# A change to a kernel

A Trainium2 kernel in raw Bass. Each change is traced through the code before it is run; then its result is given, and at the end why.

## The inputs

From the reference program:

~~~python
kernel_name = 'mk_decoder_postln_d1_seqx_r8_1b9ce9'
~~~

The reference program's inputs, by name, type and shape:

~~~text
x: float32 [32, 64, 512]
ctx_4096: float32 [32, 64, 512]
mask_BxSxS2_ff1: float32 [32, 64, 64]
L0_attn_Wq: float32 [512, 512]
L0_attn_bq: float32 [512]
L0_attn_Wk: float32 [512, 512]
L0_attn_bk: float32 [512]
L0_attn_Wv: float32 [512, 512]
L0_attn_bv: float32 [512]
L0_attn_Wo: float32 [512, 512]
L0_attn_bo: float32 [512]
L0_xattn_wq: float32 [512, 4096]
L0_xattn_wk: float32 [512, 1024]
L0_xattn_wv: float32 [512, 1024]
L0_xattn_wo: float32 [4096, 512]
L0_ffn_gate_w: float32 [16, 512]
L0_ffn_bias: float32 [16]
L0_ffn_Wg: float32 [16, 256, 512]
L0_ffn_Wu: float32 [16, 256, 512]
L0_ffn_Wd: float32 [16, 512, 256]
L0_ffn_Sg: float32 [256, 512]
L0_ffn_Su: float32 [256, 512]
L0_ffn_Sd: float32 [512, 256]
~~~

## The kernel

This version passes the check below. Parts that the changes do not touch are left out, as marked.

~~~python
import concourse.bass as bass
from concourse import mybir
from contextlib import ExitStack
F32, F16, BF16, U32 = mybir.dt.float32, mybir.dt.float16, mybir.dt.bfloat16, mybir.dt.uint32
ALU, ACT, AX = mybir.AluOpType, mybir.ActivationFunctionType, mybir.AxisListType
B, S, D = 32, 64, 512
T = B * S
P = 128
NT = T // P
TQ = 4
NQ = NT // TQ
QT = TQ * P
KD = D // P
# ... lines 14 to 17 left out
NE, TOPK, FI = 16, 4, 256
IB = FI // P
ST = P
PICKS = T * TOPK
NTILES = 79
assert NTILES >= (PICKS + NE * (ST - 1)) // ST
# ... lines 24 to 29 stand in the diff
BIG = 3.0e38
ROUND = 1.5 * 2.0 ** 23
ROOT = float(0x5F3759DF)
class Timeline:
    def __init__(self, sem, body, rounds, post=(), steps=NQ):
        self.sem, self.body, self.rounds, self.post, self.steps = sem, list(body), rounds, list(post), steps
        self.index = {k: n for n, k in enumerate(self.body)}
        self.post_index = {k: n for n, k in enumerate(self.post)}
        assert len(self.index) == len(self.body)
        self.cursor = 0
    def start(self, eng):
        eng.sem_inc(self.sem, len(self.body))
    def mark(self, instruction, name, step, also=()):
        order = self.post if step.i is None else self.body
        for n in (name, *also):
            key = n if step.i is None else (step.q, n)
            assert order[self.cursor] == key, (order[self.cursor], key)
            self.cursor = (self.cursor + 1) % len(order)
        instruction.then_inc(self.sem, 1 + len(also))
    def value(self, name, step, back=0):
        n = len(self.body)
        if step.i is None:
            if back == 0:
                return (self.rounds + 1) * n + self.post_index[name] + 1
            return self.rounds * n + self.index[(self.steps - back, name)] + 1
        q = step.q - back
        if q >= 0:
            return step.i * n + n + self.index[(q, name)] + 1
        return step.i * n + self.index[(q + self.steps, name)] + 1
# ... lines 59 to 61 left out
def events(per_step, extra=(), steps=NQ):
    out = []
    for q in range(steps):
        for name in per_step:
            out.append((q, name))
            for qq, after, names in extra:
                if qq == q and after == name:
                    out += [(q, x) for x in names]
# ... lines 70 to 76 stand in the diff
            return where.enter_context(nc.sbuf_tensor(name, shape, dt))
        def sem(name):
            return top.enter_context(nc.semaphore(name))
        bank = [top.enter_context(nc.psum_tensor(f"bank{n}", [P, 512], F32)) for n in range(8)]
        acc = sb("acc", [P, NT, D])
        xhl = sb("xhl", [P, 2, KD, T], F16)
        xh, xl = xhl[:, 0, :, :], xhl[:, 1, :, :]
# ... lines 84 to 92 left out
        FRONT, OUTW = KD * (GQ + 2) * HD2, GQ * D
# ... lines 94 to 100 left out
        def met(eng):
            eng.sem_inc(s_met, 1)
# ... lines 103 to 107 left out
        def chained(eng, s):
            n = [0]
            def chain(m):
                n[0] += 1
                m.then_inc(s, 1)
                eng.wait_ge(s, n[0])
            return chain
        class NormSteps:
            def __init__(self, tag, dve, act, pool, pe):
                self.now = Step(None, 0)
                self.DV, self.AC, self.PO, self.PE = (Timeline(sem(f"{tag}_{n}"), [], 0, order) for n, order in
                                                      (("dve", dve), ("act", act), ("pool", pool), ("pe", pe)))
            def wait(self, eng, timeline, name):
                eng.wait_ge(timeline.sem, timeline.value(name, self.now))
# ... lines 122 to 129 left out
            def root(self, act, c, n):
                rows = slice(c * TQ, (c + n) * TQ)
                self.wait(act, self.DV, f"ag{c + n - 1}")
                self.AC.mark(act.activation(rstd[:, rows, :], mv[:, rows, 1:2], ACT.Sqrt, bias=eps[:, :]), f"sq{c}", self.now)
            def inverse(self, dve, c, n):
                rows = slice(c * TQ, (c + n) * TQ)
# ... lines 136 to 140 left out
            def guess(self, dve, c):
                rows = slice(c * TQ, c * TQ + TQ)
                self.wait(dve, self.DV, f"ag{c}")
# ... lines 144 to 147 left out
            def inverse_root(self, pool, c):
                rows = slice(c * TQ, c * TQ + TQ)
                y, v, t = rstd[:, rows, :], var[:, rows, :], shift[:, rows, :]
                self.wait(pool, self.DV, f"gu{c}")
                for n in range(3):
                    for k, (out_, a_, b_) in enumerate(((t, y, y), (t, t, v), (t, t, None), (y, y, t))):
# ... lines 154 to 158 left out
                        self.wait(pool, self.PO, f"rt{c}.{n}.{k}")
# ... lines 160 to 217 left out
        def self_attention(prefetch_ctx, next_front, next_out, next_keys, next_values, ln):
            NG, FW = H1 // HG, 3 * P
            VW = HD1 + 1
            with ExitStack() as ctx:
                def b(name, shape, dt=F32):
                    return sb("sa_" + name, shape, dt, ctx)
# ... lines 224 to 236 left out
                at = b("at", [P, TQ, P])
                oh, ol = b("oh", [P, QT], F16), b("ol", [P, QT], F16)
                rows_h, rows_l = b("rows_h", [P, TQ, D], F16), b("rows_l", [P, TQ, D], F16)
                lower, upper = slice(0, KD * FW), slice(KD * FW, FRONT)
# ... lines 241 to 245 left out
                SB, PTB, PVB = [bank[2], bank[3]], [bank[4], bank[5]], [bank[6], bank[7]]
# ... lines 247 to 249 left out
                PE = Timeline(sem("sa_pe"), events(["k", "pt0", "pt1", "q", "pt2", "pt3", "s0", "s1", "pv0", "pv1", "oT", "v",
                                                    "s2", "s3", "w0", "w1", "w2", "w3"]), NG,
                              ["pt0", "pt1", "pt2", "pt3", "pv0", "pv1", "oT", "w0", "w1", "w2", "w3"])
                AC = Timeline(sem("sa_act"), events(["kh", "pe0", "pe1", "ke", "ko", "qh", "pe2", "pe3", "ex0", "oh", "vh", "ex1",
                                                     "vb", "ex2", "ex3"], [(3, "pe3", ["wfh"]), (3, "vh", ["wvh"]), (0, "ex3", ["woh"])]), NG,
                              ["pe0", "pe1", "pe2", "pe3", "oh"])
                DV = Timeline(sem("sa_dve"), events(["kl", "pl0", "pl1", "ql", "pl2", "pl3", "mx0", "sb0", "mx1", "rc0", "no0", "rc1", "no1",
# ... lines 257 to 259 left out
                PO = Timeline(sem("sa_pool"), events(["vb"]), NG)
                freed = {"k": ("w1", 1), "q": ("w0", 1), "v": ("kl", 0)}
                block = ctx.enter_context(nc.Block())
                def gbank(pe, name, st):
                    event, back = freed[name]
                    pe.wait_ge(DV.sem, DV.value(event, st, back))
# ... lines 266 to 276 left out
                def _(sp):
                    def front_weights(g):
                        for n, w in enumerate((wkT, wqT, wvT)):
                            sp.dma_start(raw_f[:, :, n * P:(n + 1) * P],
                                         w.rearrange("(k p) n -> p k n", p=P)[:, :, bass.ds(g * P, P)]).then_inc(s_rf, 16)
                    for h in range(2):
                        sp.dma_start(stage[0][:, 2 * h:2 * h + 2, :],
                                     xT.rearrange("(k p) t -> p k t", p=P)[:, 2 * h:2 * h + 2, 0:QT]).then_inc(s_st[h], 16)
# ... lines 285 to 291 left out
                    for i in range(NG - 1):
# ... lines 293 to 295 left out
                        sp.dma_start(raw_o, woT[bass.ds((i + 1) * P, P), :]).then_inc(s_ro, 16)
# ... lines 297 to 308 left out
                def _(pool):
# ... lines 310 to 325 left out
                    def rows_in(n):
                        rows = x.rearrange("(t p) d -> p t d", p=P)[:, n * TQ:(n + 1) * TQ, :]
# ... lines 328 to 392 left out
                def _(act):
# ... lines 394 to 422 left out
                    def step(i, q, last=False):
# ... lines 424 to 475 left out
                def _(dve):
# ... lines 477 to 493 left out
                    def back_norm(st, h):
                        sums = PVB[h][:, 0:16 * VW].rearrange("p (a d) -> p a d", d=VW)
# ... lines 496 to 521 left out
                    def step(i, q, last=False):
# ... lines 523 to 591 left out
                def _(pe):
# ... lines 593 to 664 left out
                    def step(i, q, last=False):
                        st = Step(i, q)
                        if q:
                            pe.wait_ge(s_xq, q)
                        def values(ts):
                            for t in ts:
                                tok = slice(q * QT + t * P, q * QT + (t + 1) * P)
                                mm = three_pass(pe, home["v"][:, t * P:(t + 1) * P],
                                                [(xh[:, k, tok], xl[:, k, tok], wf_h[:, k, 2 * P:3 * P], wf_l[:, k, 2 * P:3 * P])
                                                 for k in range(KD)])
                            return mm
                        feature_major("k", st, 0)
                        back_p(st, (0, 1))
                        feature_major("q", st, P)
                        back_p(st, (2, 3))
                        gbank(pe, "v", st)
                        values((0, 1))
                        pe.wait_ge(AC.sem, AC.value("ko", st))
                        pe.wait_ge(DV.sem, DV.value("ql", st))
                        if q == 0:
                            pe.wait_ge(s_mask, 1)
                        scores(st, (0, 1))
                        back_pv(st, 0)
                        back_pv(st, 1)
                        values((2,))
                        back_turn(st)
                        PE.mark(values((3,)), "v", st)
                        scores(st, (2, 3))
                        back_out(st)
# ... lines 694 to 711 left out
        def cross_attention(cs, sn, s_cn, s_ro, PE, ln, after, xs_rows):
            NG = HKV
            FW = GQ * HD2 + 2 * HD2
            with ExitStack() as ctx:
                def b(name, shape, dt=F32):
                    return sb("xa_" + name, shape, dt, ctx)
# ... lines 718 to 721 left out
                xs = [b(f"xs_{r}", [P, QT]) for r in range(3)]
# ... lines 723 to 725 left out
                zero, s_zero, s_zeros = b("zero", [P, D]), sem("xa_zero"), sem("xa_zeros")
                rows_h, rows_l = (z.bitcast(F16).rearrange("p (t n) -> p t n", t=TQ)
# ... lines 728 to 737 left out
                SB, PTB, PVB = [bank[2], bank[3]], [bank[4], bank[5]], [bank[6], bank[7], bank[4], bank[5]]
# ... lines 739 to 742 left out
                AC = Timeline(sem("xa_act"), events(["r0", "r1", "h0", "r2", "pe0", "pe1", "h1", "r3", "h2", "r4", "hi0", "hi1",
# ... lines 744 to 746 left out
                DV = Timeline(sem("xa_dve"), events(["cm0", "cm1", "l0", "cm2", "pl0", "pl1", "l1", "cm3", "l2",
# ... lines 748 to 751 left out
                PO = Timeline(sem("xa_pool"), events([f"{n}{r}" for r in range(NR) for n in ("sm", "ra")] + ["nm"]), NG)
# ... lines 753 to 759 left out
                def gbank(pe, name, st):
                    event, back = freed[name]
                    pe.wait_ge(DV.sem, DV.value(event, st, 1 if st.i is None and name in ("w0", "w1") else back))
                    return home[name]
                @block.sync
                def _(sp):
                    def front_weights(g):
                        c = 0
                        for w, n in ((xwq, GQ * HD2), (xwk, HD2), (xwv, HD2)):
                            sp.dma_start(raw_f[:, :, c:c + n],
                                         w.rearrange("(k p) n -> p k n", p=P)[:, :, bass.ds(g * n, n)]).then_inc(s_rf, 16)
# ... lines 771 to 779 left out
                    def store_chunk(i, q):
                        for half, buffer in enumerate((chunk_h, chunk_l)):
                            c = half * EW + (q % 2) * CH
                            sp.dma_start(ews[expert_rows(i, q), c:c + CH], buffer[:, :]).then_inc(s_cw, 16)
# ... lines 784 to 787 left out
                    for i in range(NG):
# ... lines 789 to 792 left out
                        for q in range(NQ):
                            if q == 1:
# ... lines 795 to 798 left out
                                else:
                                    sp.dma_start(blocks(raw_out, IB)(D), sd.rearrange("(k p) n -> p k n", p=P)).then_inc(s_ro, 16)
                            sp.wait_ge(DV.sem, DV.value("cl", Step(i, q)))
                            met(sp)
                            store_chunk(i, q)
# ... lines 804 to 810 stand in the diff
                        after.wait(sp, after.PO, f"lo{c}.3")
# ... lines 812 to 818 stand in the diff
                    sp.wait_ge(s_cw, 32 * (NG * NQ + 1))
                def front_part(i):
                    return [z[:, 0:KD * (FW if i < NG - 1 else 2 * FI)] for z in (raw_front, front_h, front_l)]
# ... lines 822 to 828 left out
                def _(pool):
# ... lines 830 to 832 left out
                    def step(i, q, first=False):
                        st = Step(i, q)
                        early = (i, q) == (NG - 1, NQ - 1)
                        if early:
                            for t in (0, 1):
                                after.rows_on_pool(pool, 0, t, rows_h, rows_l)
                        for r in range(NR):
                            pool.wait_ge(AC.sem, AC.value(f"r{r}", st))
                            xr = xs[r % 3][:, :].rearrange("p (a s) -> p a s", s=S)
                            PO.mark(pool.tensor_tensor(xr, xr, sn[:, :].rearrange("p (a s) -> p a s", a=1)
                                                       .to_broadcast([P, QT // S, S]), ALU.mult), f"sm{r}", st)
                            pool.wait_ge(PO.sem, PO.value(f"sm{r}", st))
                            pool.wait_ge(DV.sem, DV.value(f"cm{r}", st))
                            pool.wait_ge(DV.sem, DV.value(f"l{r - 2}", st) if r >= 2 else DV.value(f"l{NR - 1}", st, 1))
                            PO.mark(pool.tensor_tensor(rr[r % 2][:, :], x0[r % 3][:, :], xs[r % 3][:, :], ALU.add), f"ra{r}", st)
                        if early:
                            for t in (2, 3):
                                after.rows_on_pool(pool, 0, t, rows_h, rows_l)
                        pool.wait_ge(DV.sem, DV.value("rc", st))
                        s4 = sc[:, :, :, :, :].rearrange("p h t b k -> p (h t b) k")
                        PO.mark(pool.tensor_tensor(s4, s4, rs[:, :, :].rearrange("p h (t a) -> p (h t) a", a=1)
                                                   .to_broadcast([P, 16, S]), ALU.mult), "nm", st)
# ... lines 855 to 861 left out
                def _(act):
# ... lines 863 to 889 left out
                    def step(i, q, first=False):
# ... lines 891 to 948 left out
                def _(dve):
# ... lines 950 to 969 left out
                    def cosine(st, r, also=()):
                        dve.wait_ge(AC.sem, AC.value(f"r{r}", st))
                        last, back = {0: (3, 1), 1: (4, 1), 2: (2, 1), 3: (0, 0), 4: (1, 0)}[r]
                        dve.wait_ge(PO.sem, PO.value(f"ra{last}", st, back))
# ... lines 974 to 994 left out
                    def step(i, q, first=False):
# ... lines 996 to 1064 left out
                        dve.wait_ge(DV.sem, DV.value("sum", st))
# ... lines 1066 to 1082 left out
                    dve.tensor_scalar(gate_h[:, :, :], gate[:, :, :], WS, None, ALU.mult).then_inc(s_gate_v, 1)
# ... lines 1084 to 1090 left out
                def _(pe):
# ... lines 1092 to 1099 left out
                    def back_pv(st):
                        pe.wait_ge(DV.sem, DV.value("pl1", st))
                        pe.wait_ge(DV.sem, DV.value("vl", st, 1))
                        for tp in range(2):
                            for t2 in range(2):
                                t, jobs = 2 * tp + t2, []
                                for b2 in range(2):
                                    rows = slice(64 * b2, 64 * b2 + 64)
# ... lines 1108 to 1131 left out
                    def step(i, q, first=False):
# ... lines 1133 to 1192 left out
            pass
        def moe_buffers(where):
            def b(name, shape, dt=F32):
# ... lines 1196 to 1202 stand in the diff
            m.bias, m.count, m.count_h = b("bias", [P, NE]), b("count", [P, P]), b("count_h", [P, P], F16)
            m.limits, m.spare = b("limits", [P, T // ST]), b("spare", [P, 1])
            m.tok_no = b("tok_no", [P, NT])
# ... lines 1206 to 1222 stand in the diff
                    mm = pe.matmul(o[:, k * P:(k + 1) * P], m.rows[:, slot, part * D + k * P:part * D + (k + 1) * P], identh[:, :],
                                   start=True, stop=True)
            return mm
        class Stage:
            pass
        def route_and_shared(m, ln, ctx):
            def b(name, shape, dt=F32):
                return sb("ro_" + name, shape, dt, ctx)
# ... lines 1231 to 1233 left out
            top8, idx, idf = b("top8", [P, NT, 8]), b("idx", [P, NT, 8], U32), b("idf", [P, NT, 8])
            tot, rt = b("tot", [P, NT]), b("rt", [P, NT])
            pick = b("pick", [P, TOPK, NT, NE])
            where = b("where", [P, TOPK, NT, NE])
            chosen = b("chosen", [P, NT, NE], F16)
            more, till, start, end = b("more", [P, NE, T // ST]), b("till", [P, NE]), b("start", [P, NE]), b("end", [P, NE])
# ... lines 1240 to 1252 stand in the diff
            zh, zl = ([w.rearrange("p (n t) -> p n t", n=IB) for w in (o[:, IB * D:2 * IB * D], f[:, KD * 2 * FI:FRONT])]
                      for o, f in ((out_h, front_h), (out_l, front_l)))
            wf_h, wf_l = (blocks(w, KD)(2 * FI) for w in (front_h, front_l))
            wo_h, wo_l = (blocks(w, IB)(D) for w in (out_h, out_l))
            down = slice(0, IB * D)
            s_v, s_x, s_c = (sem("ro_" + n) for n in ("v", "x", "c"))
            N0 = Step(None, 0)
            CONSTANTS = 9
            def quad(name, q, n):
                return [f"{name}{q}.{k}" for k in range(n)]
            def several(name, *n):
                return [f"{name}{k}" for k in n]
# ... lines 1265 to 1278 stand in the diff
            def sync(sp):
                sp.dma_start(m.bias[:, :], gbias.rearrange("(a n) -> a n", a=1).to_broadcast([P, NE])).then_inc(s_c, 16)
                for dst, src in ((m.count, iota), (m.count_h, iotah), (m.ones, ones), (m.lower, lower), (m.limits, limits),
                                 (m.tok_no, tokno), (m.spare, spare)):
                    sp.dma_start(dst[:, :], src).then_inc(s_c, 16)
                sp.dma_start(m.below[:, :, :], below).then_inc(s_c, 16)
                for q in (2, 3):
                    rows = xs[q * QT:(q + 1) * QT, :].rearrange("(t p) n -> p t n", p=P)
                    ln.wait(sp, ln.PO, f"lo{q}.3")
                    sp.dma_start(rows[:, :, 0:D], rows_h[q]).then_inc(s_x, 16)
                    sp.dma_start(rows[:, :, D:2 * D], rows_l[q]).then_inc(s_x, 16)
                sp.wait_ge(s_x, 64)
# ... lines 1291 to 1299 stand in the diff
                        wait(pool, AC, f"zh{q}.{n}")
                        if q >= 2:
                            wait(pool, PE, f"y{q - 2}.3")
                        PO.mark(pool.tensor_tensor(zl[q % 2][:, n, :], z[:, n, :], zh[q % 2][:, n, :], ALU.subtract), f"zl{q}.{n}", N0)
                for c in (2, 3):
                    for t in range(TQ):
                        ln.rows_on_pool(pool, c, t, rows_h[c], rows_l[c])
                low_parts(0)
                low_parts(1)
# ... lines 1309 to 1314 stand in the diff
            def scalar(act):
                def shared(q):
                    for n in range(IB):
                        wait(act, PE, f"gu{q}.{n}")
# ... lines 1319 to 1342 left out
            def vector(dve):
                n_ = [0]
                def then(i):
                    n_[0] += 1
                    i.then_inc(s_v, 1)
                    dve.wait_ge(s_v, n_[0])
                def products(q, ns=range(IB)):
                    for n in ns:
                        wait(dve, AC, f"si{q}.{n}")
                        if q:
                            wait(dve, PO, f"zl{q - 1}.{n}")
                        DV.mark(dve.scalar_tensor_tensor(z[:, n, :], bank[3 + 2 * n][:, :], OS / WS, sgl[:, n, :],
                                                         ALU.mult, ALU.mult), f"z{q}.{n}", N0)
                def locate(*groups):
                    for g in groups:
                        if g >= NB:
                            wait(dve, PE, f"place{g - NB}")
                        for n in range(NR):
                            j, t = (g * NR + n) // NT, (g * NR + n) % NT
                            dve.tensor_scalar(at_col[g % NB][:, n, :], ioh[:, 0:COLS], col[:, j, t:t + 1], m.tok_no[:, t:t + 1],
                                              ALU.is_equal, ALU.mult)
                            i = dve.tensor_scalar(at_row[g % NB][:, n, :], ioh[:, :], row[:, j, t:t + 1], None, ALU.is_equal)
                        DV.mark(i, f"at{g}", N0)
                def add(q, ts=range(TQ)):
                    for t in ts:
                        wait(dve, PE, f"y{q}.{t}")
                        DV.mark(dve.scalar_tensor_tensor(acc[:, q * TQ + t, :], bank[6 + t % 2][:, :], 1 / (WS * OS),
                                                         acc[:, q * TQ + t, :], ALU.mult, ALU.add), f"y{q}.{t}", N0)
# ... lines 1371 to 1427 left out
                DV.mark(dve.scalar_tensor_tensor(out_l[:, down], raw_out[:, down], WS, out_h[:, down], ALU.mult, ALU.subtract), "down", N0)
                wait(dve, DV, "slots")
                locate(0)
                add(0, (0, 1))
# ... lines 1432 to 1444 stand in the diff
                then(dve.tensor_reduce(filled[:, :], bank[0][:, 0:TOPK * COLS].rearrange("p (j c) -> p c j", j=TOPK), AX.X, ALU.add))
                DV.mark(dve.tensor_scalar(m.list[:, :], filled[:, :], -1.0, 0.0, ALU.add, ALU.max), "list", N0)
                wide = [1, NTILES + 2, NE]
                then(dve.tensor_tensor(past[:, :, :], io[0:1, 0:NTILES + 2].rearrange("p (n a) -> p n a", a=1).to_broadcast(wide),
# ... lines 1449 to 1454 left out
                add(2)
                floor_of_quotient(third[:, :], own[:, :], RING)
# ... lines 1457 to 1480 stand in the diff
                    for t in ts:
                        tok = slice(t * P, (t + 1) * P)
                        mm = three_pass(pe, bank[0][:, t * NE:(t + 1) * NE],
                                        [(xh[:, k, tok], xl[:, k, tok], gate_h[:, k, :], gate_l[:, k, :]) for k in range(KD)])
                    return mm
                def place_picks(*groups):
                    for g in groups:
                        wait(pe, DV, f"at{g}")
# ... lines 1489 to 1494 left out
                def front(q, ns=range(IB)):
                    tok = slice(q * QT, (q + 1) * QT)
                    for n in ns:
                        if q:
                            wait(pe, DV, f"z{q - 1}.{n}")
                        for u in range(2):
                            c = u * FI + n * P
                            mm = three_pass(pe, bank[2 + 2 * n + u][:, :],
                                            [(wf_h[:, k, c:c + P], wf_l[:, k, c:c + P], xh[:, k, tok], xl[:, k, tok])
                                             for k in range(KD)])
                        PE.mark(mm, f"gu{q}.{n}", N0)
                def back(q, ts=range(TQ)):
                    if q == 0:
                        wait(pe, DV, "down")
                    wait(pe, PO, f"zl{q}.1")
                    for t in ts:
                        if t >= 2:
                            wait(pe, DV, f"y{q}.{t - 2}")
                        elif q:
                            wait(pe, DV, f"y{q - 1}.{t + 2}")
                        tok = slice(t * P, (t + 1) * P)
                        PE.mark(three_pass(pe, bank[6 + t % 2][:, :], [(zh[q % 2][:, n, tok], zl[q % 2][:, n, tok], wo_h[:, n, :], wo_l[:, n, :])
                                                                       for n in range(IB)]), f"y{q}.{t}", N0)
# ... lines 1518 to 1536 left out
                for t in range(NT):
                    mm = pe.matmul(bank[1][:, NT * NE:(NT + 1) * NE], m.ones[:, :], chosen[:, t, :], start=t == 0, stop=t == NT - 1)
                PE.mark(mm, "counts", N0)
                front(1)
# ... lines 1541 to 1551 stand in the diff
                back(2)
                for t in range(2):
                    pe.wait_ge(m.s_rows[t], 16)
                wait(pe, DV, "z3.1")
# ... lines 1556 to 1562 left out
        def experts(m, ln):
            U = 4
            LAST = Step(NTILES // U, NTILES % U)
            with ExitStack() as ctx:
                def b(name, shape, dt=F32):
                    return sb("mo_" + name, shape, dt, ctx)
                routing, combined = route_and_shared(m, ln, ctx), combine_and_normalise(m)
                sg, z = ([raw_out[:, (2 * n + j) * FI:(2 * n + j + 1) * FI] for j in range(2)] for n in range(2))
                zh, zl = ([b(f"{n}{j}", [P, IB, P], F16) for j in range(2)] for n in ("zh", "zl"))
                yo = [raw_front[:, j * D:(j + 1) * D] for j in range(U)]
                s_yo = [sem(f"mo_s_yo{j}") for j in range(U)]
                XH, XL, GU, ZT, Y = bank[0], bank[1], [bank[2], bank[3]], [bank[4], bank[5]], [bank[6], bank[7]]
                def per_step(names, odd):
# ... lines 1576 to 1582 stand in the diff
                    return Step(s // U, s % U)
                def turns(s):
                    return s + 2 < NTILES
# ... lines 1586 to 1592 stand in the diff
                        eng.wait_ge(s_yo[s % U], s // U * 16)
                    return yo[s % U]
                @block.sync
                def _(sp):
                    routing.sync(sp)
                    routing.wait(sp, routing.DV, "tables")
# ... lines 1599 to 1604 left out
                    sp.wait_ge(m.s_w, 16 * NE)
                    combined.sync(sp, s_yo)
                @block.gpsimd
# ... lines 1608 to 1627 stand in the diff
                            pool.indirect_dma_start((ya, yb)[t % 2][:, :], bass.IndirectOffsetOnAxis(m.to[:, t:t + 1], 0), y[:, :], None,
                                                    compute_op=ALU.add).then_inc(s_yo[t % U], 16)
                    for j in range(U):
                        pool.wait_ge(s_yo[j], 16 * len(range(j, NTILES, U)))
                @block.scalar
                def _(act):
                    routing.scalar(act)
                    AC.start(act)
                    routing.wait(act, routing.DV, "tables")
                    for s in range(NTILES):
                        st, par = step(s), s % 2
                        act.wait_ge(PE.sem, PE.value("gu", st))
# ... lines 1640 to 1656 left out
                def _(dve):
                    routing.vector(dve)
                    DV.start(dve)
                    for s in range(NTILES):
# ... lines 1661 to 1671 stand in the diff
                        dve.wait_ge(AC.sem, AC.value("zh", st))
                        DV.mark(dve.tensor_tensor(zl[par][:, :, :].rearrange("p n t -> p (n t)"), ZT[par][:, 0:FI],
                                                  zh[par][:, :, :].rearrange("p n t -> p (n t)"), ALU.subtract), "zl", st)
                    combined.vector(dve)
                @block.tensor
                def _(pe):
# ... lines 1678 to 1681 left out
                    def gate_and_up(s, w):
                        st, par = step(s), s % 2
                        pe.wait_ge(AC.sem, AC.value("xh", st, 2))
                        pe.wait_ge(DV.sem, DV.value("xl", st, 2))
# ... lines 1686 to 1689 left out
                    def down(s, w, before=()):
                        st, par, c = step(s + 1), s % 2, KD * 2 * FI
                        pe.wait_ge(AC.sem, AC.value("zh", st, 1))
                        pe.wait_ge(DV.sem, DV.value("zl", st, 1))
# ... lines 1694 to 1703 left out
                    routing.wait(pe, routing.DV, "tables")
                    routing.wait(pe, routing.AC, "xh1")
                    routing.wait(pe, routing.DV, "xl1")
                    pe.wait_ge(m.s_w, 32)
                    for s in range(NTILES):
# ... lines 1709 to 1711 left out
                        if turns(s):
                            t = s + 2
                            if s == 0:
                                routing.wait(pe, routing.DV, "to")
                            pe.wait_ge(m.s_rows[t % U], t // U * 16 + 16)
                            pe.wait_ge(AC.sem, AC.value("xh", st, 1))
                            pe.wait_ge(DV.sem, DV.value("xl", st, 1))
                            mm = turn_rows(pe, m, t % U, XH, XL)
                            PE.mark(mm, "turn", st, ("y",) if s == 0 else ())
                        if s:
                            if s == 1:
                                routing.wait(pe, routing.DV, "y3.3")
# ... lines 1724 to 1730 left out
                    down(NTILES - 1, before, ("gu", "turn"))
        def combine_and_normalise(m):
            even = m.ring[:, :].bitcast(F32)[:, 0:NT * D].rearrange("p (t d) -> p t d", t=NT)
# ... lines 1734 to 1741 stand in the diff
            def wait(eng, tl, name):
                eng.wait_ge(tl.sem, tl.value(name, N0))
            def sync(sp, s_yo):
                for j in (1, 3):
                    sp.wait_ge(s_yo[j], 16 * len(range(j, NTILES, 4)))
                for q in range(NQ):
                    sp.dma_start(odd[:, q * TQ:(q + 1) * TQ, :], yb[q * QT:(q + 1) * QT, :].rearrange("(t p) d -> p t d", p=P)
                                 ).then_inc(s_odd[q], 16)
                for j in (0, 2):
                    sp.wait_ge(s_yo[j], 16 * len(range(j, NTILES, 4)))
                for t in range(NT):
                    sp.dma_start(even[:, t, :], ya[t * P:(t + 1) * P, :]).then_inc(s_even[t], 16)
                for t in range(NT):
                    wait(sp, AC, f"no{t}")
                    sp.dma_start(out[t * P:(t + 1) * P, :], acc[:, t, :]).then_inc(s_out, 16)
                sp.wait_ge(s_out, 16 * NT)
            def scalar(act):
                for t in range(NT + LATE):
                    if t < NT:
                        wait(act, DV, f"ag{t}")
                        AC.mark(act.activation(rstd[:, t, :], mv[:, t, 1:2], ACT.Sqrt, bias=eps[:, :]), f"sq{t}", N0)
                    if t >= LATE:
                        n = t - LATE
                        wait(act, DV, f"sh{n}")
# ... lines 1766 to 1780 stand in the diff
                    if t >= LATE:
                        n = t - LATE
                        wait(dve, AC, f"sq{n}")
# ... lines 1784 to 1789 left out
        with ExitStack() as held:
# ... lines 1791 to 1809 left out
            def next_out(sp):
                sp.dma_start(blocks(raw_out, GQ)(D), xwo[0:GQ * HD2, :].rearrange("(h p) n -> p h n", p=P)).then_inc(s_xo, 16)
# ... lines 1812 to 1819 left out
            xa_pe = Timeline(sem("xa_pe"), events(["r0", "r1", "r2", "pt0", "pt1", "r3", "r4", "pv0", "pv1", "pv2", "pv3", "v",
# ... lines 1821 to 1846 left out
def kernel(**inputs):
# ... lines 1848 to 1887 left out
    nc = bacc.Bacc("TRN2", target_bir_lowering=False, num_devices=1)
    given, args = {}, []
    for name, a in arrays.items():
# ... lines 1891 to 1899 stand in the diff
    r = run_bass_kernel_spmd(nc, [given], core_ids=[0])
    return r.results[0]["out_0"].reshape(B, S, D)
~~~

## The check

Each version is built for the chip and then run in the instruction-level simulator with its race detector on. The run must end, and the outputs must be finite and agree with the reference within bounds. A version can fail by a data race, a semaphore race, a deadlock, NaN or inf, wrong values, a read of memory that it has not written, or a refusal by the build. The simulator fills memory that was never written with NaN and refuses most reads of bytes that still belong to an earlier tile.

## Change 1, to the kernel above

~~~diff
--- before.py
+++ after.py
@@ -24,6 +24,7 @@
 COLS = NTILES + 4
 RING = 4
 EW = KD * 2 * FI + IB * D
+ROW = 2 * D + 2 * TOPK
 EPS = 1e-5
 WS = 64.0
 OS = 64.0
@@ -70,7 +71,7 @@
     return out
 def build(nc, x, xT, cT, maskf, wqT, wkT, wvT, b3, woT, bo, xwq, xwk, xwv, xwo,
           gwT, gbias, sgu, sd, ew, causal, cosT, sinT, parity, eye,
-          iota, iotah, tokno, spare, limits, below, ones, lower, xs, ya, yb, wt, ews, out):
+          iota, iotah, tokno, spare, limits, below, ones, lower, xs, ya, yb, ews, out):
     top = ExitStack()
     with top:
         def sb(name, shape, dt=F32, where=top):
@@ -804,7 +805,7 @@
                             if (i, q) != (NG - 1, NQ - 1):
                                 load_chunk(i, q + 1)
                             if i * NQ + q <= NT:
-                                for sums in (ya, yb):
+                                for sums in (ya, yb) if i * NQ + q == NT else (ya,):
                                     sp.dma_start(sums[bass.ds((i * NQ + q) * P, P), :], zero[:, :]).then_inc(s_zeros, 16)
                     for c in range(2):
                         rows = xs_rows[c * QT:(c + 1) * QT, :].rearrange("(t p) n -> p t n", p=P)
@@ -812,7 +813,7 @@
                         sp.dma_start(rows[:, :, 0:D], rows_h).then_inc(s_xr, 16)
                         sp.dma_start(rows[:, :, D:2 * D], rows_l).then_inc(s_xr, 16)
                     sp.wait_ge(s_xr, 64)
-                    sp.wait_ge(s_zeros, 16 * 2 * (NT + 1))
+                    sp.wait_ge(s_zeros, 16 * (NT + 2))
                     sp.wait_ge(s_ro, 16 * (NG + 1))
                     sp.wait_ge(s_cr, 16 * NG * NQ)
                     sp.wait_ge(s_gate, 16)
@@ -1196,7 +1197,7 @@
                 return sb("moe_" + name, shape, dt, where)
             m = MoeBuffers()
             m.ring, m.s_w = b("ring", [P, RING * 2 * EW], F16), sem("moe_w")
-            m.rows, m.s_rows = b("rows", [P, 4, 2 * D], F16), [sem(f"moe_rows{j}") for j in range(4)]
+            m.rows, m.s_rows = b("rows", [P, 4, ROW], F16), [sem(f"moe_rows{j}") for j in range(4)]
             m.xth = [b(f"xth{p}", [P, KD, ST], F16) for p in range(2)]
             m.xtl = [b(f"xtl{p}", [P, KD, ST], F16) for p in range(2)]
             m.list = b("list", [P, COLS], U32)
@@ -1206,17 +1207,16 @@
             m.below, m.ones, m.lower = b("below", [P, NE, NE]), b("ones", [P, P], F16), b("lower", [P, P], F16)
             m.place = b("place", [1, NTILES + 1], U32)
             m.need, m.free = b("need", [1, NTILES + 2], U32), b("free", [1, NE], U32)
-            m.to, m.pick = b("to", [P, COLS], U32), b("pick", [P, COLS], U32)
-            m.weight, m.s_weight, m.s_wt = b("weight", [P, 4]), [sem(f"moe_weight{j}") for j in range(4)], sem("moe_wt")
+            m.to, m.which = b("to", [P, COLS], U32), b("which", [P, COLS, TOPK])
+            m.weight, m.of_pick, m.s_wt, m.s_yb = b("weight", [P, 4]), b("of_pick", [P, TOPK]), sem("moe_wt"), sem("moe_yb")
             m.w4 = b("w4", [P, NT, TOPK])
             return m
         def expert_weights(sp, m, e):
             sp.dma_start(m.ring[:, (e % RING) * 2 * EW:(e % RING + 1) * 2 * EW], ews[e * P:(e + 1) * P, :]).then_inc(m.s_w, 16)
         def gather_rows(pool, m, t):
             pool.indirect_dma_start(m.rows[:, t % 4, :], None, xs[:, :], bass.IndirectOffsetOnAxis(m.list[:, t:t + 1], 0)).then_inc(m.s_rows[t % 4], 16)
-        def gather_weights(pool, m, t):
-            pool.indirect_dma_start(m.weight[:, t % 4:t % 4 + 1], None, wt[:, :],
-                                    bass.IndirectOffsetOnAxis(m.pick[:, t:t + 1], 0)).then_inc(m.s_weight[t % 4], 16)
+        def weights_of(m, t):
+            return m.rows[:, t % 4, 2 * D:].bitcast(F32)
         def turn_rows(pe, m, slot, high, low):
             for part, o in enumerate((high, low)):
                 for k in range(KD):
@@ -1240,13 +1240,13 @@
             prior, past, own = b("prior", [P, NE, NE]), b("past", [1, NTILES + 2, NE]), b("own", [1, NTILES + 2])
             third = b("third", [1, NTILES + 2])
             slotf, col, row = b("slotf", [P, TOPK, NT]), b("col", [P, TOPK, NT]), b("row", [P, TOPK, NT])
-            filled, empty, later = b("filled", [P, COLS]), b("empty", [P, COLS]), b("later", [P, TOPK - 1, COLS])
+            filled, empty = b("filled", [P, COLS]), b("empty", [P, COLS])
             NR, NB = 8, 4
             PLACES = TOPK * NT // NR
             at_row, at_col = ([b(f"{w}{n}", [P, NR, c], F16) for n in range(NB)] for w, c in (("at_row", P), ("at_col", COLS)))
             def halves(x):
                 return x.rearrange("p (t n) -> p t n", t=TQ)
-            rows_h = {2: halves(m.rows[:, 2:4, :].rearrange("p h n -> p (h n)")), 3: halves(m.rows[:, 0:2, :].rearrange("p h n -> p (h n)"))}
+            rows_h = {q: halves(m.rows[:, h:h + 2, :].rearrange("p h n -> p (h n)")[:, 0:TQ * D]) for q, h in ((2, 2), (3, 0))}
             rows_l = {2: halves(raw_front[:, 0:1024].bitcast(F16)), 3: halves(raw_front[:, 1024:2048].bitcast(F16))}
             sgl = raw_front[:, 2048:3072].rearrange("p (n t) -> p n t", n=IB)
             z = raw_out[:, IB * D:2 * IB * D].rearrange("p (n t) -> p n t", n=IB)
@@ -1265,14 +1265,14 @@
             assert PLACES == 8
             PE = Timeline(sem("ro_pe"), [], 0,
                           ["logits"] + quad("gu", 0, IB) + ["counts"] + quad("gu", 1, IB) + ["y0.0", "y0.1", "place0", "y0.2", "y0.3"]
-                          + quad("gu", 2, IB) + several("place", 1, 2, 3) + ["y1.0", "y1.1", "place4", "y1.2", "y1.3", "gu3.0"]
+                          + ["gu2.0", "y1.0", "y1.1", "gu2.1"] + several("place", 1, 2, 3) + ["y1.2", "y1.3", "place4", "gu3.0"]
                           + several("place", 5, 6, 7) + ["gu3.1"] + quad("y", 2, TQ) + ["turn"] + quad("y", 3, TQ))
             shared_act = [f"{w}{q}.{n}" for q in range(NQ) for w in ("si", "zh") for n in range(IB)]
             AC = Timeline(sem("ro_act"), [], 0, ["sig", "down"] + shared_act + ["xh0", "xh1"])
             DV = Timeline(sem("ro_dve"), [], 0,
                           ["chosen"] + quad("z", 0, IB) + ["slots", "down", "at0", "y0.0", "y0.1"] + quad("z", 1, IB) + ["at1", "y0.2", "y0.3"]
-                          + several("at", 2, 3, 4) + quad("z", 2, IB) + ["at5", "y1.0", "y1.1", "at6", "y1.2", "y1.3", "at7", "z3.0"]
-                          + ["list", "z3.1"] + quad("y", 2, TQ) + ["tables", "w4", "xl0", "xl1", "y3.0", "y3.1", "to", "y3.2", "y3.3"])
+                          + several("at", 2, 3) + ["y1.0", "y1.1", "w4", "at4"] + quad("z", 2, IB) + ["at5", "y1.2", "y1.3", "at6", "at7", "z3.0"]
+                          + ["list", "z3.1"] + quad("y", 2, TQ) + ["tables", "xl0", "xl1", "y3.0", "y3.1", "to", "ws0", "ws1", "y3.2", "y3.3"])
             PO = Timeline(sem("ro_pool"), [], 0, [x for q in range(NQ) for x in quad("zl", q, IB)])
             def wait(eng, tl_, name):
                 eng.wait_ge(tl_.sem, tl_.value(name, N0))
@@ -1291,9 +1291,14 @@
                 for e in range(RING):
                     if e:
                         sp.wait_ge(m.s_w, 16 * e)
+                    if e == 2:
+                        wait(sp, DV, "w4")
+                        sp.dma_start(xs[:, 2 * D:].rearrange("(t p) n -> p t n", p=P), m.w4[:, :, :].rearrange("p t j -> p (t j)").bitcast(F16)
+                                     .rearrange("p (t n) -> p t n", t=NT)).then_inc(m.s_wt, 16)
                     expert_weights(sp, m, e)
-                wait(sp, DV, "w4")
-                sp.dma_start(wt.rearrange("(t p j) a -> p t (j a)", p=P, j=TOPK), m.w4[:, :, :]).then_inc(m.s_wt, 16)
+                for q in range(NQ):
+                    wait(sp, DV, f"y{q}.3")
+                    sp.dma_start(yb[q * QT:(q + 1) * QT, :].rearrange("(t p) d -> p t d", p=P), acc[:, q * TQ:(q + 1) * TQ, :]).then_inc(m.s_yb, 16)
             def gpsimd(pool):
                 def low_parts(q):
                     for n in range(IB):
@@ -1309,6 +1314,7 @@
                 low_parts(2)
                 pool.wait_ge(s_x, 64)
                 wait(pool, DV, "list")
+                pool.wait_ge(m.s_wt, 16)
                 for t in range(4):
                     gather_rows(pool, m, t)
                 low_parts(3)
@@ -1432,13 +1438,19 @@
                 products(1)
                 locate(1)
                 add(0, (2, 3))
-                locate(2, 3, 4)
+                locate(2, 3)
+                add(1, (0, 1))
+                then(dve.tensor_reduce(tot[:, :], top8[:, :, 0:TOPK], AX.X, ALU.add))
+                then(dve.tensor_scalar(tot[:, :], tot[:, :], 1e-20, None, ALU.add))
+                then(dve.reciprocal(rt[:, :], tot[:, :]))
+                DV.mark(dve.scalar_tensor_tensor(m.w4[:, :, :], top8[:, :, 0:TOPK], 1 / (WS * OS),
+                                                 rt[:, :].rearrange("p (t a) -> p t a", a=1).to_broadcast([P, NT, TOPK]),
+                                                 ALU.mult, ALU.mult), "w4", N0)
+                locate(4)
                 products(2)
                 locate(5)
-                add(1, (0, 1))
-                locate(6)
                 add(1, (2, 3))
-                locate(7)
+                locate(6, 7)
                 products(3, (0,))
                 wait(dve, PE, f"place{PLACES - 1}")
                 found = bank[0][:, 0:TOPK * COLS].rearrange("p (j c) -> p j c", j=TOPK)
@@ -1457,24 +1469,18 @@
                 then(dve.scalar_tensor_tensor(own[:, :], third[:, :], -float(RING), own[:, :], ALU.mult, ALU.add))
                 dve.memset(m.place[:, 0:1], 0)
                 DV.mark(dve.tensor_scalar(m.place[:, 1:], own[:, 0:NTILES], 2.0 * EW, None, ALU.mult), "tables", N0)
-                then(dve.tensor_reduce(tot[:, :], top8[:, :, 0:TOPK], AX.X, ALU.add))
-                then(dve.tensor_scalar(tot[:, :], tot[:, :], 1e-20, None, ALU.add))
-                then(dve.reciprocal(rt[:, :], tot[:, :]))
-                DV.mark(dve.scalar_tensor_tensor(m.w4[:, :, :], top8[:, :, 0:TOPK], 1 / (WS * OS),
-                                                 rt[:, :].rearrange("p (t a) -> p t a", a=1).to_broadcast([P, NT, TOPK]),
-                                                 ALU.mult, ALU.mult), "w4", N0)
                 wait(dve, PE, "turn")
                 for t in range(2):
                     DV.mark(dve.tensor_copy(m.xtl[t][:, :, :].rearrange("p k t -> p (k t)"), bank[4 + t][:, :]), f"xl{t}", N0)
                 add(3, (0, 1))
-                for j in range(1, TOPK):
-                    i = dve.tensor_scalar(later[:, j - 1, :], found[:, j, :], 0.0, float(j), ALU.is_gt, ALU.mult)
+                then(dve.tensor_scalar(m.which[:, :, :].rearrange("p c j -> p j c"), found[:, :, :], 0.0, None, ALU.is_gt))
                 then(dve.tensor_scalar(empty[:, :], filled[:, :], 0.0, None, ALU.is_equal))
                 then(dve.tensor_scalar(filled[:, :], filled[:, :], -1.0, 0.0, ALU.add, ALU.max))
-                dve.scalar_tensor_tensor(m.to[:, :], empty[:, :], m.spare[:, 0:1], filled[:, :], ALU.mult, ALU.add)
-                then(dve.scalar_tensor_tensor(filled[:, :], filled[:, :], float(TOPK), later[:, 0, :], ALU.mult, ALU.add))
-                then(dve.tensor_tensor(filled[:, :], filled[:, :], later[:, 1, :], ALU.add))
-                DV.mark(dve.tensor_tensor(m.pick[:, :], filled[:, :], later[:, 2, :], ALU.add), "to", N0)
+                DV.mark(dve.scalar_tensor_tensor(m.to[:, :], empty[:, :], m.spare[:, 0:1], filled[:, :], ALU.mult, ALU.add), "to", N0)
+                for t in range(2):
+                    then(dve.tensor_tensor(m.of_pick[:, :], weights_of(m, t), m.which[:, t, :], ALU.mult))
+                    DV.mark(dve.tensor_reduce(m.weight[:, t:t + 1], m.of_pick[:, :], AX.X, ALU.add), f"ws{t}", N0)
+                    wait(dve, DV, f"ws{t}")
                 add(3, (2, 3))
             def tensor(pe):
                 def logits(ts):
@@ -1541,11 +1547,12 @@
                 back(0, (0, 1))
                 place_picks(0)
                 back(0, (2, 3))
-                front(2)
+                front(2, (0,))
+                back(1, (0, 1))
+                front(2, (1,))
                 place_picks(1, 2, 3)
-                back(1, (0, 1))
+                back(1, (2, 3))
                 place_picks(4)
-                back(1, (2, 3))
                 front(3, (0,))
                 place_picks(5, 6, 7)
                 front(3, (1,))
@@ -1576,7 +1583,7 @@
                     return [(q, n) for q in range(U) for n in names if n != "y" or q % 2 == odd]
                 PE = Timeline(sem("mo_pe"), events(["gu", "turn", "y", "zt"], steps=U), 0, [], U)
                 AC = Timeline(sem("mo_act"), per_step(["si", "xh", "y", "zh"], 1), 0, [], U)
-                DV = Timeline(sem("mo_dve"), per_step(["z", "xl", "y", "zl"], 0), 0, [], U)
+                DV = Timeline(sem("mo_dve"), per_step(["z", "xl", "wp", "ws", "y", "zl"], 0), 0, [], U)
                 assert LAST.q % 2
                 block = ctx.enter_context(nc.Block())
                 def step(s):
@@ -1586,7 +1593,10 @@
                 def out_of(st):
                     return AC if st.q % 2 else DV
                 def weight(eng, s):
-                    eng.wait_ge(m.s_weight[s % U], (s // U + 1) * 16)
+                    if s < 2:
+                        routing.wait(eng, routing.DV, f"ws{s}")
+                    else:
+                        eng.wait_ge(DV.sem, DV.value("ws", step(s - 2)))
                     return m.weight[:, s % U:s % U + 1]
                 def stored(eng, s):
                     if s >= U:
@@ -1608,20 +1618,22 @@
                 def _(pool):
                     routing.gpsimd(pool)
                     routing.wait(pool, routing.PE, "turn")
-                    pool.wait_ge(m.s_wt, 16)
                     for s in range(NTILES + 1):
                         st = step(s)
                         if s >= 2 and s + U < NTILES:
                             pool.wait_ge(PE.sem, PE.value("turn", st, 2))
+                            pool.wait_ge(DV.sem, DV.value("ws", st, 2))
+                        elif s < 2:
+                            routing.wait(pool, routing.DV, f"ws{s}")
                         if s + U < NTILES:
                             gather_rows(pool, m, s + U)
                         if s == 0:
                             routing.wait(pool, routing.DV, "to")
-                        if s < NTILES:
-                            gather_weights(pool, m, s)
                         if s:
                             tl, t = out_of(st), s - 1
                             y = stored(pool, t)
+                            if t == 1:
+                                pool.wait_ge(m.s_yb, 16 * NQ)
                             if t >= 2:
                                 pool.wait_ge(s_yo[(t - 2) % U], ((t - 2) // U + 1) * 16)
                             pool.wait_ge(tl.sem, tl.value("y", st))
@@ -1661,11 +1673,16 @@
                         st, par = step(s), s % 2
                         dve.wait_ge(AC.sem, AC.value("si", st))
                         i = dve.scalar_tensor_tensor(z[par][:, :], GU[par][:, FI:2 * FI], OS / WS, sg[par][:, :], ALU.mult, ALU.mult)
-                        DV.mark(i, "z", st, () if turns(s) else ("xl",))
+                        DV.mark(i, "z", st, () if turns(s) else ("xl", "wp", "ws"))
                         if turns(s):
                             dve.wait_ge(PE.sem, PE.value("turn", st))
                             i = dve.tensor_copy(m.xtl[par][:, :, :].rearrange("p k t -> p (k t)"), XL[:, :])
-                            DV.mark(i, "xl", st, ("y",) if s == 0 else ())
+                            DV.mark(i, "xl", st)
+                            t = s + 2
+                            DV.mark(dve.tensor_tensor(m.of_pick[:, :], weights_of(m, t), m.which[:, t, :], ALU.mult), "wp", st)
+                            dve.wait_ge(DV.sem, DV.value("wp", st))
+                            i = dve.tensor_reduce(m.weight[:, t % U:t % U + 1], m.of_pick[:, :], AX.X, ALU.add)
+                            DV.mark(i, "ws", st, ("y",) if s == 0 else ())
                         if out_of(st) is DV and s:
                             dve.wait_ge(PE.sem, PE.value("y", st))
                             DV.mark(dve.tensor_scalar(stored(dve, s - 1)[:, :], Y[(s + 1) % 2][:, :], weight(dve, s - 1), None, ALU.mult), "y", st)
@@ -1734,8 +1751,7 @@
             odd = xhl[:, :, :, :].rearrange("p a k t -> p (a k t)").bitcast(F32).rearrange("p (t d) -> p t d", t=NT)
             s_even, s_odd, s_out = [sem(f"co_even{t}") for t in range(NT)], [sem(f"co_odd{q}") for q in range(NQ)], sem("co_out")
             N0, LATE = Step(None, 0), 1
-            DV = Timeline(sem("co_dve"), [], 0, [f"odd{t}" for t in range(NT)]
-                          + [x for t in range(NT + LATE) for x in ([f"even{t}", f"st{t}", f"ag{t}"] if t < NT else [])
+            DV = Timeline(sem("co_dve"), [], 0, [x for t in range(NT + LATE) for x in ([f"sum{t}", f"st{t}", f"ag{t}"] if t < NT else [])
                              + ([f"iv{t - LATE}", f"sh{t - LATE}"] if t >= LATE else [])])
             AC = Timeline(sem("co_act"), [], 0, [x for t in range(NT + LATE) for x in ([f"sq{t}"] if t < NT else [])
                                                  + ([f"no{t - LATE}"] if t >= LATE else [])])
@@ -1766,15 +1782,12 @@
                         AC.mark(act.activation(acc[:, n, :], acc[:, n, :], ACT.Identity, bias=shift[:, n, 0:1], scale=rstd[:, n, 0:1]),
                                 f"no{n}", N0)
             def vector(dve):
-                for t in range(NT):
-                    dve.wait_ge(s_odd[t // TQ], 16)
-                    DV.mark(dve.tensor_tensor(acc[:, t, :], acc[:, t, :], odd[:, t, :], ALU.add), f"odd{t}", N0)
                 for t in range(NT + LATE):
                     if t < NT:
+                        dve.wait_ge(s_odd[t // TQ], 16)
                         dve.wait_ge(s_even[t], 16)
-                        wait(dve, DV, f"odd{t}")
-                        DV.mark(dve.tensor_tensor(acc[:, t, :], acc[:, t, :], even[:, t, :], ALU.add), f"even{t}", N0)
-                        wait(dve, DV, f"even{t}")
+                        DV.mark(dve.tensor_tensor(acc[:, t, :], odd[:, t, :], even[:, t, :], ALU.add), f"sum{t}", N0)
+                        wait(dve, DV, f"sum{t}")
                         DV.mark(dve.bn_stats(ln_st[:, t, :], acc[:, t, :]), f"st{t}", N0)
                         wait(dve, DV, f"st{t}")
                         DV.mark(dve.bn_aggr(mv[:, t, :], ln_st[:, t, :]), f"ag{t}", N0)
@@ -1891,9 +1904,8 @@
         a = np.ascontiguousarray(a)
         given[f"in_{name}"] = a
         args.append(nc.dram_tensor(f"in_{name}", a.shape, mybir.dt.from_np(a.dtype), kind="ExternalInput").ap())
-    args.append(nc.dram_tensor("scratch_x", (T, 2 * D), F16, kind="Internal").ap())
+    args.append(nc.dram_tensor("scratch_x", (T, ROW), F16, kind="Internal").ap())
     args += [nc.dram_tensor(f"scratch_y{half}", (T + P, D), F32, kind="Internal").ap() for half in range(2)]
-    args.append(nc.dram_tensor("scratch_wt", (PICKS, 1), F32, kind="Internal").ap())
     args.append(nc.dram_tensor("scratch_w", (NE * P, 2 * EW), F16, kind="Internal").ap())
     out = nc.dram_tensor("out_0", (T, D), F32, kind="ExternalOutput").ap()
     build(nc, *args, out)
~~~

### Trace

1. Hunks in order.
- `ROW = 2*D + 2*TOPK` = 1032; `wt` leaves the arguments.
- Zeroing: `ya` in all trips, `yb` only at trip 16; the `s_zeros` total becomes 16*(NT+2).
- `m.rows` slots become 1032 wide; `pick` gives way to `which` [P,83,4]; `of_pick`, `s_yb` are new; the `s_weight` semaphores go; `weights_of` replaces `gather_weights`.
- `later` goes; `rows_h` is cut to 2048 elements.
- Routing PE and DV orders change.
- SP stores w4 into `xs` at e == 2 and acc into `yb`.
- Pool waits `s_wt` before the first gathers.
- DV computes w4 early, then `which`, `ws0`, `ws1`.
- Experts gain `wp`, `ws`; pool waits are altered.
- Combine adds `odd + even` only; `scratch_x` widens.

2. Zeroing count. Trips 0 to 16 post 17 increments for `ya`; trip 16 posts one for `yb`. 18*16 = 288 = 16*(NT+2). Rows T to T+127 of `yb` are zeroed at trip 16; rows 0 to T-1 come from the four acc stores. No row of `yb` is left unwritten.

3. Slot layout. A slot is 2064 bytes, so slot t's weights start at 2064*t + 2048, a multiple of 4. `.bitcast(F32)` turns 8 F16 into 4 F32, matching `m.which[:, t, :]`. `rows_h[2]` flattens slots 2 and 3 to 2064 elements and keeps `0:TQ * D` = 2048, which splits as [4,512]. `turn_rows` still reads columns 0 to 1023.

4. w4 into `xs`. The source is [P,16,4] F32, flattened to 64, bitcast to 128 F16, split [P,16,8]; the destination is [P,16,8]. Token t*128+p matches on both sides. Could a gather read `xs` too early? Columns below 1024 for q = 2, 3 are covered by `s_x` at 64, those for 0, 1 by `s_xr` at 64, and the tail by `pool.wait_ge(m.s_wt, 16)` before `for t in range(4)`. Every column of each row is written by then. One unease remains: fp32 bits travel under an F16 dtype. This is a same-dtype copy, so nothing converts them, and the only compute reader uses the F32 view.

5. Routing DV order by hand: at1, y0.2, y0.3, at2, at3, y1.0, y1.1, w4, at4, z2.0, z2.1, at5, y1.2, y1.3, at6, at7, z3.0, list, z3.1, y2, tables, xl0, xl1, y3.0, y3.1, to, ws0, ws1, y3.2, y3.3. The code calls them in exactly this order, so `mark` does not assert. PE: y0.3, gu2.0, y1.0, y1.1, gu2.1, place1-3, y1.2, y1.3, place4, gu3.0, place5-7, gu3.1; the calls agree.

6. Does that pair deadlock? PE gu2.0 needs z1.0, early on DV. PE y1.0 needs zl1.1 and y0.2; y0.2 needs only PE y0.2, already issued. place1-3 need at1-at3, which precede y1.0 on DV. DV y1.0 needs PE y1.0, issued before place1. PE y1.2 needs DV y1.0. at4 needs place0. place4 needs at4, reached after w4, which waits on nothing later. z2 needs si2 from gu2 and zl1. gu3.0 needs z2.0. at5, at6, at7 need place1-3. z3.0 needs gu3.0; `list` needs place7; gu3.1 needs z2.1. The graph has no cycle. Banks are 2,3 and 4,5 for gu, 6,7 for y and 0 for place; from q = 1 on each gu write is held by the z waits printed, and each y write past the first two by the y waits.

7. SP: at e == 2 it waits w4, which needs nothing from SP after the earlier x stores. Then it waits y3.3. That needs `turn`, hence rows 0 and 1, hence `s_wt`, posted earlier in SP order. It also needs zl3.1, from pool after the gathers. No loop arises. Expert weights beyond four start later, but steps before them do not gate y3.3.

8. `which`. `found` lies in bank 0. Could PE overwrite it as XH? Step 0's turn waits `"to"`, marked after `then(...m.which...)`. One PSUM input is legal for VectorE. For a filled slot exactly one j is positive, so the product sum selects that pick's weight; an empty slot gives 0 with a finite row 0. `to` reads `empty` and `filled` after `then` waits.

9. First weights. ws0 reads slot 0's tail; the gather is covered because PE waited `m.s_rows[t]` before `turn` and DV waits `turn`. The product is waited by `then` before the reduce; `ws0` is waited before `of_pick` is rewritten.

10. Expert steps. s=0: marks z, xl, wp, ws with y, zl, equal to the body for q=0. s=1: z, xl, wp, ws, zl. s=40: z, xl, wp, ws, y, zl, with t=42. s=77: z with xl, wp, ws; then zl, since q=1. s=78: the same joint mark, then y and zl. `weight(eng, s)` for s=2 waits ws at step 0, and s=78 waits step 76, the last turning step. All exist.

11. Slot reuse. Pool at s regathers slot s%4; its old tile s was turned and read by wp at step s-2. The waits `"turn", st, 2` and `"ws", st, 2` cover both; s = 0, 1 use `ws{s}` plus routing `turn`. Weight column: step s writes tile s+2, last used by tile s-2 at step s-1. When s is even, that reader is ScalarE; DV at s has waited AC `si` of s, counted after AC `y` of s-1. When s is odd the reader is VectorE itself, earlier in its FIFO. The overwrite is ordered both ways.

12. Same-engine hazards: wp to ws is a read after write, and the Trainium skill's Vector page says the DRAIN does not make that safe; `dve.wait_ge(DV.sem, DV.value("wp", st))` stands between. For the weight read by y, `weight` supplies the wait.

13. `yb`. The acc stores follow `y{q}.3`, the last add of that quarter. An accumulating DMA loses other writes in flight, as the DMA page warns; pool at t == 1 waits `16 * NQ` = 64, all four stores complete. Four DMAs share a semaphore, but only the full total is waited. t=3 waits `s_yo[1]` at 16. The other odd tiles chain likewise.

14. Combine. The sum writes acc: are the acc stores finished reading? `s_odd` follows all `s_yo[1]`, whose first DMA was issued after the `s_yb` wait, so yes. acc's shared part now enters through `yb` once and is not added again. The marks sum, st, ag, iv, sh match the timeline. The sum is waited before `bn_stats`.

15. Space: buffers in the experts phase grow 996 + 64 + 16 and lose 996 from `later`, about 80 bytes net. The full total cannot be formed, and where `moe_buffers` is placed is left out.

16. No fault appears in the printed lines. The riskiest new access is the weight tail read from gathered rows, closed by `s_wt` before the gathers, `turn` before the read, and `ws` before the regather; next is the accumulate onto `yb`, closed by `s_yb` at 64. Residual risk lies in the hidden placement of buffers and the F16-typed carriage of fp32 bits. The forecast is a pass.

Verdict before the run: it passes the check (chance of passing: 83 in 100).

### Result

The version produced NaN or inf.

~~~text
NonfiniteError: moe_w4 has 214 nan elements, 1.30615234375%
~~~

## Trying a fix

The message names `moe_w4`, which is `m.w4`, [128, 16, 4] in F32, so 8192 floats. 214 elements at 1.30615234375 % make a total of 16384, twice 8192: the check counted the F16 view. The change's store into `xs[:, 2 * D:]` reads it through `.bitcast(F16)`. The low half of a finite float holds arbitrary mantissa bits, and where bits 10 to 14 are all ones F16 reads NaN or inf. Step 4 saw the view but not that a transfer's values are tested under its dtype. `gather_rows` moves the same tails as F16 and would fail next. A repair can carry store and gather as F32. A pair of finite F16 values read as F32 never has an all-ones exponent, so whole rows can travel as F32 with the test left on; `scratch_x` therefore becomes F32.

~~~diff
--- before.py
+++ after.py
@@ -811,6 +811,6 @@
                         rows = xs_rows[c * QT:(c + 1) * QT, :].rearrange("(t p) n -> p t n", p=P)
                         after.wait(sp, after.PO, f"lo{c}.3")
-                        sp.dma_start(rows[:, :, 0:D], rows_h).then_inc(s_xr, 16)
-                        sp.dma_start(rows[:, :, D:2 * D], rows_l).then_inc(s_xr, 16)
+                        sp.dma_start(rows[:, :, 0:D // 2], rows_h.bitcast(F32)).then_inc(s_xr, 16)
+                        sp.dma_start(rows[:, :, D // 2:D], rows_l.bitcast(F32)).then_inc(s_xr, 16)
                     sp.wait_ge(s_xr, 64)
                     sp.wait_ge(s_zeros, 16 * (NT + 2))
@@ -1215,5 +1215,5 @@
             sp.dma_start(m.ring[:, (e % RING) * 2 * EW:(e % RING + 1) * 2 * EW], ews[e * P:(e + 1) * P, :]).then_inc(m.s_w, 16)
         def gather_rows(pool, m, t):
-            pool.indirect_dma_start(m.rows[:, t % 4, :], None, xs[:, :], bass.IndirectOffsetOnAxis(m.list[:, t:t + 1], 0)).then_inc(m.s_rows[t % 4], 16)
+            pool.indirect_dma_start(m.rows[:, t % 4, :].bitcast(F32), None, xs[:, :], bass.IndirectOffsetOnAxis(m.list[:, t:t + 1], 0)).then_inc(m.s_rows[t % 4], 16)
         def weights_of(m, t):
             return m.rows[:, t % 4, 2 * D:].bitcast(F32)
@@ -1286,6 +1286,6 @@
                     rows = xs[q * QT:(q + 1) * QT, :].rearrange("(t p) n -> p t n", p=P)
                     ln.wait(sp, ln.PO, f"lo{q}.3")
-                    sp.dma_start(rows[:, :, 0:D], rows_h[q]).then_inc(s_x, 16)
-                    sp.dma_start(rows[:, :, D:2 * D], rows_l[q]).then_inc(s_x, 16)
+                    sp.dma_start(rows[:, :, 0:D // 2], rows_h[q].bitcast(F32)).then_inc(s_x, 16)
+                    sp.dma_start(rows[:, :, D // 2:D], rows_l[q].bitcast(F32)).then_inc(s_x, 16)
                 sp.wait_ge(s_x, 64)
                 for e in range(RING):
@@ -1294,6 +1294,5 @@
                     if e == 2:
                         wait(sp, DV, "w4")
-                        sp.dma_start(xs[:, 2 * D:].rearrange("(t p) n -> p t n", p=P), m.w4[:, :, :].rearrange("p t j -> p (t j)").bitcast(F16)
-                                     .rearrange("p (t n) -> p t n", t=NT)).then_inc(m.s_wt, 16)
+                        sp.dma_start(xs[:, D:].rearrange("(t p) n -> p t n", p=P), m.w4[:, :, :]).then_inc(m.s_wt, 16)
                     expert_weights(sp, m, e)
                 for q in range(NQ):
@@ -1905,5 +1904,5 @@
         given[f"in_{name}"] = a
         args.append(nc.dram_tensor(f"in_{name}", a.shape, mybir.dt.from_np(a.dtype), kind="ExternalInput").ap())
-    args.append(nc.dram_tensor("scratch_x", (T, ROW), F16, kind="Internal").ap())
+    args.append(nc.dram_tensor("scratch_x", (T, ROW // 2), F32, kind="Internal").ap())
     args += [nc.dram_tensor(f"scratch_y{half}", (T + P, D), F32, kind="Internal").ap() for half in range(2)]
     args.append(nc.dram_tensor("scratch_w", (NE * P, 2 * EW), F16, kind="Internal").ap())
~~~

Every transfer into or out of `scratch_x` is now F32: 256 + 256 + 4 = 516 words a row, the same 2064 bytes. The weights keep their own dtype, and paired finite F16 values stay finite, so the message should go. Semaphore counts, order and space are unchanged. Risks are a bitcast refused on one of the rearranged views, a use of `xs` in a left-out line, and a second fault in the new order that this one hid. A pass is likely. Chance of passing: 77 in 100.

The patched version failed with a data race.

~~~text
RaceCondition: Single-core race (core 0)
WRITE(moe_of_pick) without proper synchronization with prior op READ(moe_of_pick) which is DVE instruction #1740, but this WRITE is only synchronized with DVE instructions through #1739.
Prior Instruction I-24459 : DVE TensorReduce out=[dt.float32@moe_weight_set+2:[[4, 128], [1, 1]]] in=[dt.float32@moe_of_pick_set:[[4, 128], [1, 4]]] op=AluOpType.add axis=AxisListType.X  update:S[mo_dve]+=2
Current Instruction I-24466 : DVE TensorTensor out=[dt.float32@moe_of_pick_set:[[4, 128], [1, 4]]] in=[dt.float32@moe_rows_set+2060:[[2064, 128], [1, 4]], dt.float32@moe_which_set+12:[[332, 128], [1, 4]]] op=AluOpType.mult  update:S[mo_dve]++1
~~~

### A second try, on top of the first

The first fault is gone; another that it hid now shows. The message sets instruction #1740, the reduce that writes `moe_weight` column 2 from `moe_of_pick`, against the multiply reading `moe_rows` at 2060 = 3 * 516 + 512 and `moe_which` at 12 = 3 * 4. They are tile 2's "ws" at step 0, whose `+=2` is its joint mark with "y", and tile 3's "wp" at step 1. One `m.of_pick` serves both. The change waits "wp" before the reduce, but nothing waits the reduce before the next multiply: DVE is synchronized only through #1739. Trace step 12 covered only the read after write. Each multiply must wait the previous step's "ws". A second buffer would only defer the same wait. The routing pair already waits `ws{t}`; the later "wp" wait also covers the weight column's earlier DVE read.

~~~diff
--- before.py
+++ after.py
@@ -1679,4 +1679,5 @@
                             DV.mark(i, "xl", st)
                             t = s + 2
+                            dve.wait_ge(DV.sem, DV.value("ws", st, 1))
                             DV.mark(dve.tensor_tensor(m.of_pick[:, :], weights_of(m, t), m.which[:, t, :], ALU.mult), "wp", st)
                             dve.wait_ge(DV.sem, DV.value("wp", st))
~~~

The wait names the preceding "ws", earlier on the same engine, so it cannot deadlock and adds no mark. At step 0 its value lies within the count that `DV.start` posts, and routing has already waited "ws1". At step 1 the joint `+=2` reaches it. Weight columns, slot regathers and the `yb` stores stay ordered by the waits printed. What remains is a fault past this point, in the accumulates or the combine, that the two stops hid; a pass is likely. Chance of passing: 82 in 100.

The patched version passed the check.

The pass confirms both patches together. F32 in `scratch_x` cures the first fault for the check; the wait on "ws" orders the reuse of `m.of_pick`. No run tested the gather's dtype alone, nor a chip. "A second buffer would only defer the same wait" is false: the "wp" wait of the step between already counts the "ws" two steps back. The patch gives up the freedom to start a multiply before the previous reduce is done.

## Why change 1 failed

The check lists NaN or inf as a failure, and the first message names a buffer, not an output: values are tested under the dtype of the access. Before the change `m.w4` was stored as F32.

The race detector wants an overwrite ordered after an earlier read, even on one engine. No "wp" or "ws" existed before.

By the DMA page a copy without a cast leaves the bytes alone, so no wrong value came of the F16 view.

On a chip. Only the checker objects to this; by the code and the pages no harm to the result on a chip follows (not run).

The trace in hindsight. Step 4 reached the line and closed it wrongly: "This is a same-dtype copy, so nothing converts them, and the only compute reader uses the F32 view." That settles the bytes. It left unasked whether a value test looks at a DMA's operands. The check does not limit "NaN or inf" to the outputs. With 8192 low halves, about one in 32 non-finite, roughly 256 were to be expected, so the failure was practically certain. Step 16 named the F16 carriage as residual risk, yet gave no count and found no fault in the printed lines, where two stood.

Step 12 listed the read of `m.of_pick` after its write, but not the next write after that read. Step 9 had asked that very question of the routing pair, where `ws0` is waited before `m.of_pick` is rewritten; step 10 listed the marks of the loop without asking it again. Step 11 rests the reuse of the weight column at odd steps on the reader being "earlier in its FIFO", a reason that this check does not accept. The column is ordered all the same, because the "wp" wait before the reduce counts the "y" of the step before. Steps 2, 3 and 5 hold in their counts, slot layout and order of marks, and the patched version keeps them.

To carry over. When a change packs fp32 data into an F16 buffer, check the dtype of the view through which every DMA reads as well as the compute reads: under a checker that tests values on the way, low halves of fp32 words read as fp16 can give NaN, while finite fp16 pairs read as fp32 do not. For a scratch tile reused in a loop, check the next write against the last read as well as the read against the write.
